# Attention softmax: the row maximum and the exponent's bias computed by one Vector instruction per score block, on negated scores

A Trainium2 kernel in raw Bass, reviewed for correctness before it was run.

## The reference

~~~python
import numpy as np
import jax
import jax.numpy as jnp
def _softmax(x, axis=-1):
    return jax.nn.softmax(x, axis=axis)
def _gelu(x):
    return jax.nn.gelu(x, approximate=True)
def _silu(x):
    return jax.nn.silu(x)
def _sigmoid(x):
    return jax.nn.sigmoid(x)
def _layernorm(x, axis=-1, eps=1e-05):
    m = jnp.mean(x, axis=axis, keepdims=True)
    v = jnp.var(x, axis=axis, keepdims=True)
    return (x - m) / jnp.sqrt(v + eps)
def _scatter_add(tgt, idx, src, axis=0):
    return tgt.at[idx].add(src)
def _segment_sum(src, seg, n):
    return jax.ops.segment_sum(src, seg, n)
kernel_name = 'mk_flamingo_gated_d1_seqx_r4_1268f4'
def setup_inputs(seed: int=0):
    np.random.seed(seed)
    _w = jnp.asarray
    def _rec_inputs():
        import jax
        import jax.numpy as jnp
        _rk = jax.random.key(seed)
        x = 0.002226 + 0.9996 * jax.random.normal(jax.random.fold_in(_rk, 1), (32, 112, 256), jnp.float32)
        _lenS = 112 - jax.random.randint(jax.random.fold_in(_rk, 7), (32,), 0, max(1, 112 // 4) + 1, jnp.int32)
        _lenS2 = 375 - jax.random.randint(jax.random.fold_in(_rk, 8), (32,), 0, max(1, 375 // 4) + 1, jnp.int32)
        _ctx_1024P = jax.random.normal(jax.random.fold_in(_rk, 11), (32, 16, 256), jnp.float32)
        _ctx_1024c = jax.random.dirichlet(jax.random.fold_in(_rk, 511), 0.3 * jnp.ones((16,), jnp.float32), (32, 375))
        _ctx_1024t = jnp.einsum('bsk,bkd->bsd', _ctx_1024c, _ctx_1024P)
        _ctx_1024t = _ctx_1024t * jax.lax.rsqrt(jnp.mean(jnp.square(_ctx_1024t)) + 1e-12) * 0.953939
        ctx_1024 = -0.000125008 + 0.999885 * (_ctx_1024t + 0.3 * jax.random.normal(jax.random.fold_in(_rk, 611), (32, 375, 256), jnp.float32))
        _g = jax.random.normal(jax.random.fold_in(_rk, 9001), (2, 1), jnp.float32)
        _g = jnp.sign(_g) * jnp.maximum(jnp.abs(_g), 1.0) + (_g == 0) * 1.0
        g_xattn = _g[0]
        g_ffn = _g[1]
        return (x, ctx_1024, g_xattn, g_ffn)
    x, ctx_1024, g_xattn, g_ffn = _rec_inputs()
    def _L0_xattn_setup():
        import jax, jax.numpy as jnp
        import numpy as np
        EPS = 1e-05
        def layer_norm(x, g, b):
            mu = jnp.mean(x, axis=-1, keepdims=True)
            var = jnp.var(x, axis=-1, keepdims=True)
            return (x - mu) * jax.lax.rsqrt(var + EPS) * g + b
        key = jax.random.key(seed)
        ks = jax.random.split(key, 8)
        dim, heads, dim_head = (256, 16, 64)
        inner = heads * dim_head
        b, n, m = (8, 1024, 64)
        s = dim ** (-0.5)
        return {'x': jax.random.normal(ks[0], (b, n, dim), jnp.float32), 'latents': jax.random.normal(ks[1], (b, m, dim), jnp.float32), 'ln_m_g': jnp.ones((dim,), jnp.float32), 'ln_m_b': jnp.zeros((dim,), jnp.float32), 'ln_l_g': jnp.ones((dim,), jnp.float32), 'ln_l_b': jnp.zeros((dim,), jnp.float32), 'Wq': jax.random.normal(ks[2], (dim, inner), jnp.float32) * s, 'Wkv': jax.random.normal(ks[3], (dim, 2 * inner), jnp.float32) * s, 'Wout': jax.random.normal(ks[4], (inner, dim), jnp.float32) * s}
    _L0_xattn_all = _L0_xattn_setup()
    _L0_xattn_in = {k: v for k, v in _L0_xattn_all.items() if k in ('ln_m_g', 'ln_m_b', 'ln_l_g', 'ln_l_b', 'Wq', 'Wkv', 'Wout')}
    del _L0_xattn_all
    def _L0_ffn_setup():
        import jax, jax.numpy as jnp
        import numpy as np
        TOP_K = 2
        key = jax.random.key(seed)
        ks = jax.random.split(key, 6)
        B, S, D, F, E = (2, 512, 256, 1024, 8)
        sd = 1.0 / np.sqrt(D)
        sf = 1.0 / np.sqrt(F)
        return {'x': jax.random.normal(ks[0], (B, S, D), jnp.float32), 'gate_w': jax.random.normal(ks[1], (D, E), jnp.float32) * sd, 'w1': jax.random.normal(ks[2], (E, D, F), jnp.float32) * sd, 'b1': jax.random.normal(ks[3], (E, F), jnp.float32) * 0.01, 'w2': jax.random.normal(ks[4], (E, F, D), jnp.float32) * sf, 'b2': jax.random.normal(ks[5], (E, D), jnp.float32) * 0.01}
    _L0_ffn_all = _L0_ffn_setup()
    _L0_ffn_in = {k: v for k, v in _L0_ffn_all.items() if k in ('gate_w', 'w1', 'b1', 'w2', 'b2')}
    del _L0_ffn_all
    return {'x': x, 'ctx_1024': ctx_1024, 'g_xattn': g_xattn, 'g_ffn': g_ffn, 'L0_xattn_ln_m_g': _L0_xattn_in['ln_m_g'], 'L0_xattn_ln_m_b': _L0_xattn_in['ln_m_b'], 'L0_xattn_ln_l_g': _L0_xattn_in['ln_l_g'], 'L0_xattn_ln_l_b': _L0_xattn_in['ln_l_b'], 'L0_xattn_Wq': _L0_xattn_in['Wq'], 'L0_xattn_Wkv': _L0_xattn_in['Wkv'], 'L0_xattn_Wout': _L0_xattn_in['Wout'], 'L0_ffn_gate_w': _L0_ffn_in['gate_w'], 'L0_ffn_w1': _L0_ffn_in['w1'], 'L0_ffn_b1': _L0_ffn_in['b1'], 'L0_ffn_w2': _L0_ffn_in['w2'], 'L0_ffn_b2': _L0_ffn_in['b2']}
def reference(x, ctx_1024, g_xattn, g_ffn, L0_xattn_ln_m_g, L0_xattn_ln_m_b, L0_xattn_ln_l_g, L0_xattn_ln_l_b, L0_xattn_Wq, L0_xattn_Wkv, L0_xattn_Wout, L0_ffn_gate_w, L0_ffn_w1, L0_ffn_b1, L0_ffn_w2, L0_ffn_b2):
    import jax
    import jax.numpy as jnp
    def _L0_xattn_ref(x, latents, ln_m_g, ln_m_b, ln_l_g, ln_l_b, Wq, Wkv, Wout):
        import jax, jax.numpy as jnp
        import numpy as np
        EPS = 1e-05
        def layer_norm(x, g, b):
            mu = jnp.mean(x, axis=-1, keepdims=True)
            var = jnp.var(x, axis=-1, keepdims=True)
            return (x - mu) * jax.lax.rsqrt(var + EPS) * g + b
        heads, dim_head = (16, 64)
        scale = dim_head ** (-0.5)
        x = layer_norm(x, ln_m_g, ln_m_b)
        lat = layer_norm(latents, ln_l_g, ln_l_b)
        b, m, _ = lat.shape
        q = lat @ Wq
        kv_input = jnp.concatenate([x, lat], axis=1)
        kv = kv_input @ Wkv
        k, v = jnp.split(kv, 2, axis=-1)
        def split_heads(t):
            return t.reshape(t.shape[0], t.shape[1], heads, dim_head).transpose(0, 2, 1, 3)
        q, k, v = (split_heads(q), split_heads(k), split_heads(v))
        dots = jnp.einsum('bhid,bhjd->bhij', q, k) * scale
        attn = jax.nn.softmax(dots, axis=-1)
        out = jnp.einsum('bhij,bhjd->bhid', attn, v)
        out = out.transpose(0, 2, 1, 3).reshape(b, m, heads * dim_head)
        return out @ Wout
    def _L0_ffn_ref(x, gate_w, w1, b1, w2, b2):
        import jax, jax.numpy as jnp
        import numpy as np
        TOP_K = 2
        B, S, D = x.shape
        T = B * S
        xf = x.reshape(T, D)
        gate_scores = jax.nn.softmax(xf @ gate_w, axis=-1)
        topk_scores, topk_idx = jax.lax.top_k(gate_scores, TOP_K)
        topk_scores = topk_scores / jnp.sum(topk_scores, axis=-1, keepdims=True)
        h = jax.nn.gelu(jnp.einsum('td,edf->etf', xf, w1) + b1[:, None, :], approximate=False)
        y = jnp.einsum('etf,efd->etd', h, w2) + b2[:, None, :]
        tok = jnp.arange(T)
        y_sel = y[topk_idx.T, tok[None, :]]
        out = jnp.einsum('kt,ktd->td', topk_scores.T, y_sel)
        return out.reshape(B, S, D)
    x = x + jnp.tanh(g_xattn[0]) * _L0_xattn_ref(ctx_1024, _layernorm(x, axis=-1), L0_xattn_ln_m_g, L0_xattn_ln_m_b, L0_xattn_ln_l_g, L0_xattn_ln_l_b, L0_xattn_Wq, L0_xattn_Wkv, L0_xattn_Wout)
    x = x + jnp.tanh(g_ffn[0]) * _L0_ffn_ref(_layernorm(x, axis=-1), L0_ffn_gate_w, L0_ffn_w1, L0_ffn_b1, L0_ffn_w2, L0_ffn_b2)
    return x
_drawn_inputs = setup_inputs
def setup_inputs(seed=0):
    import zlib
    import numpy as np
    out = dict(_drawn_inputs(seed))
    spreads = {'L0_xattn_ln_m_g': (1.0, 0.2),
     'L0_xattn_ln_m_b': (0.0, 0.1),
     'L0_xattn_ln_l_g': (1.0, 0.2),
     'L0_xattn_ln_l_b': (0.0, 0.1)}
    factors = {'L0_ffn_b1': 8.0, 'L0_ffn_b2': 8.0}
    for name, (base, spread) in spreads.items():
        noise = np.random.default_rng([zlib.crc32(name.encode()), seed]).standard_normal(out[name].shape)
        drawn = base * np.exp(spread * noise) if base else spread * noise
        out[name] = jnp.asarray(drawn.astype(out[name].dtype))
    for name, factor in factors.items():
        out[name] = (out[name] * factor).astype(out[name].dtype)
    return out
~~~

## The kernel before

This version passed the check below.

Parts that the change does not touch are left out, as marked.

~~~python
import concourse.bass as bass
from concourse import mybir
from contextlib import ExitStack
F32 = mybir.dt.float32
F32R = mybir.dt.float32r
F16 = mybir.dt.float16
I32 = mybir.dt.int32
U32 = mybir.dt.uint32
ALU = mybir.AluOpType
ACT = mybir.ActivationFunctionType
AX = mybir.AxisListType
NB, LQ, LC, D = 32, 112, 375, 256
H, DH = 16, 64
LK = LC + LQ
LKP = LK + LK % 2
KD = D // 128
CT, CP = 3, LC // 3
NP = H // 2
KT = 4
INNER = H * DH
E, TOPK, F = 8, 2, 1024
EPS = 1e-5
ROWS = 256
TILES = (NB * LQ * TOPK + E * (ROWS - 1)) // ROWS
X_SCALE = 1024.0
P_SHIFT = 14 * 0.6931471805599453
V_SCALE = 2.0 ** -23
PS = 4
LAG = 4
def span(t):
    return t // NP, t % NP
STEPS = range(-3 * NP, NB * NP + 3 * NP)
PAIRS = NB * NP
# ... lines 34 to 47 left out
UNITS = [u for t in STEPS for u in units_of(t)]
UNIT_NUMBER = {u: n for n, u in enumerate(UNITS)}
def attention(nc, x, ctx_in, g_x, ln_m_g, ln_m_b, ln_l_g, ln_l_b, wq, wkv, wout, gate_w, x2_out, xn_out, top_v, top_i, ident, w1, w2, peaks):
    with ExitStack() as st:
        sb = lambda name, shape, dt=F32: st.enter_context(nc.sbuf_tensor(name, shape, dt))
        sem = lambda name: st.enter_context(nc.semaphore(name))
        bank = lambda name: st.enter_context(nc.psum_tensor(name, [128, 512], F32))
        wkv_hi = sb("wkv_hi", [128, KD, 2 * INNER], F16)
        wkv_lo = sb("wkv_lo", [128, KD, 2 * INNER], F16)
        wq_hi = sb("wq_hi", [128, KD, INNER], F16)
        wq_lo = sb("wq_lo", [128, KD, INNER], F16)
        wout_hi = sb("wout_hi", [128, NP, D], F16)
        wout_lo = sb("wout_lo", [128, NP, D], F16)
        gate_sb = sb("gate_sb", [128, KD, E])
        affine = sb("affine", [128, 4, KD])
# ... lines 63 to 69 left out
        scale_i = sb("att_scale_i", [128, 2, 4], I32)
        scale = scale_i[:, 0].bitcast(F32)
        inverse = scale_i[:, 1].bitcast(F32)
        undo = sb("att_undo", [128, 6])
        ctx_sb = sb("ctx_sb", [128, 2, CT, D])
        x_sb = sb("x_sb", [128, 2, D])
        norm_sb = sb("norm_sb", [128, CT + 1, D])
        stats = sb("stats", [128, CT + 1, 6])
        moments = sb("moments", [128, CT + 1, 2])
        rstd = sb("rstd", [128, 2, CT + 1])
        half = sb("half", [128, CT + 1])
        eps = sb("eps", [128, CT + 1])
        kv_f = sb("kv_f", [128, KD, LKP])
        kv_hi = sb("kv_hi", [128, 2, KD, LKP], F16)
        kv_lo = sb("kv_lo", [128, 2, KD, LKP], F16)
        q_hi = sb("q_hi", [128, NP, LQ], F32R)
        q_lo = sb("q_lo", [128, NP, LQ], F32R)
        k_hi = sb("k_hi", [128, NP, LKP], F32R)
        k_lo = sb("k_lo", [128, NP, LKP], F32R)
        v_sb = sb("v_sb", [128, 2, KT, H, 2, DH], F16)
        p_f = sb("p_f", [128, 2, 2, 512])
        p_parts = sb("p_parts", [128, PS, 2, 2, 512], F16)
        pt_sb = sb("pt_sb", [128, PS, 16 * LQ + 16], F16)
        neg_max = sb("neg_max", [128, 2, 4])
        shift = sb("shift", [128, 2, 4])
        row_sum = sb("row_sum", [128, 4, 4])
        inv_sum = sb("inv_sum", [128, 4, 4])
        o_sum = sb("o_sum", [128, 2, 4, DH])
        o_f = sb("o_f", [128, 2, 4, DH])
        o_parts = sb("o_parts", [128, 2, 2, INNER], F16)
        ot_sb = sb("ot_sb", [128, 2, 16 * LQ + 16], F16)
        res_sb = sb("res_sb", [128, 2, D])
        x2_sb = sb("x2_sb", [128, 2, D])
        xn_sb = sb("xn_sb", [128, 2, D])
        stats2 = sb("stats2", [128, 6])
        moments2 = sb("moments2", [128, 2])
        rstd2 = sb("rstd2", [128, 2])
        xnt_sb = sb("xnt_sb", [128, KD, LQ])
        logits_sb = sb("logits_sb", [128, E])
        max_v = sb("max_v", [128, 8])
        max_i = sb("max_i", [128, 8], U32)
        w_part = sb("w_part", [128, 2, 512])
        scores_ps = [bank(f"scores_ps{n}") for n in range(4)]
        proj_ps = [bank("proj_ps0"), bank("proj_ps1")]
        pv_ps = bank("pv_ps")
        tail_ps = bank("tail_ps")
        w_loaded = sem("w_loaded"); wq_loaded = sem("wq_loaded"); wout_loaded = sem("wout_loaded"); small_loaded = sem("small_loaded")
        part_loaded = sem("part_loaded"); peak_done = sem("peak_done"); set_up = sem("set_up"); tanh_done = sem("tanh_done")
        scale_step = sem("scale_step"); peaks_moved = sem("att_peaks_moved"); scales_ready = sem("att_scales_ready")
        w_high = sem("att_w_high"); w_ready = sem("w_ready"); v_cleared = sem("v_cleared")
        ctx_loaded = [sem("ctx_loaded0"), sem("ctx_loaded1")]
        res_loaded = [sem("res_loaded0"), sem("res_loaded1")]
        stats_done = sem("stats_done"); moments_done = sem("moments_done"); pool_step = sem("pool_step")
        norm_done = sem("norm_done")
        proj_done = sem("proj_done")
        kq_high = sem("kq_high"); kq_low = sem("kq_low"); v_high = sem("v_high"); v_low = sem("v_low")
        kv_affine = sem("kv_affine"); kvhi_done = sem("kvhi_done"); kvlo_done = sem("kvlo_done")
        scores_done = sem("scores_done"); max_done = sem("max_done"); bias_done = sem("bias_done"); exp_done = sem("exp_done")
        p_high = sem("p_high"); p_low = sem("p_low"); p_moved = [sem(f"p_moved{n}") for n in range(PS)]
        pv_done = sem("pv_done"); inv_done = sem("inv_done"); o_summed = sem("o_summed"); o_scaled = sem("o_scaled"); o_high = sem("o_high"); o_low = sem("o_low")
        o_moved = [sem("o_moved0"), sem("o_moved1")]
        out_done = sem("out_done"); x2_done = sem("x2_done"); stats2_done = sem("stats2_done"); rstd2_done = sem("rstd2_done")
        xn_done = sem("xn_done"); xnt_done = sem("xnt_done"); xnt_copied = sem("xnt_copied"); logits_done = sem("logits_done")
        logits_copied = sem("logits_copied"); top_done = sem("top_done"); stored = [sem("stored0"), sem("stored1")]
        block = st.enter_context(nc.Block())
        v_flat = v_sb[:, :, :, :, :, :].rearrange("p a b c e d -> p (a b c e d)").bitcast(F32)
        stage = v_flat[:, 0:KD * 2 * INNER].rearrange("p (k n) -> p k n", k=KD)
        stage_q = v_flat[:, KD * 2 * INNER:KD * 3 * INNER].rearrange("p (k n) -> p k n", k=KD)
        stage_out = v_flat[:, KD * 3 * INNER:KD * 3 * INNER + NP * D].rearrange("p (j n) -> p j n", j=NP)
        def unit_ready(kind, index):
            n = UNIT_NUMBER[kind, index]
            return n + 1, proj_ps[n % 2]
        def kq_count(kind, index):
            if kind == "K":
                b, j = span(index)
                return 10 * b + j + 1 + (1 if j >= 4 else 0)
            b, h = index // 2, index % 2
            return 10 * b + (5 if h == 0 else 10)
        def out_batch(t, step):
            b, j = span(t - step)
            return b if j == 0 and is_batch(b) else None
        POOL_BASE, POOL_COUNT = 7 + PS + 2, 4
# ... lines 152 to 154 left out
        def _(sp):
# ... lines 156 to 162 left out
            for n, a in enumerate((ln_m_g, ln_m_b, ln_l_g, ln_l_b)):
                sp.dma_start(affine[:, n, :], a.rearrange("(k p) -> p k", p=128), allow_slow_non_contiguous=True).then_inc(small_loaded, 16)
            sp.dma_start(tanh_g[:, :], g_x.partition_broadcast(128)).then_inc(small_loaded, 16)
            sp.dma_start(gate_sb[:, :, :], gate_w.rearrange("(k p) e -> p k e", p=128)).then_inc(small_loaded, 16)
# ... lines 167 to 169 left out
            for t in STEPS:
                b, j = span(t)
                for p in (t - 2, t - 1):
                    if t % 2 == 1 or not is_pair(p):
                        continue
                    s = p % PS
                    sp.wait_ge(p_low, 2 * p + 2)
                    if p >= PS:
                        sp.wait_ge(pv_done, p - PS + 1)
# ... lines 179 to 215 left out
        def _(pool):
# ... lines 217 to 219 left out
            pool.affine_select(out=ident[:, :], in_=ident[:, :], compare_op=ALU.not_equal, fill=1.0, base=0,
                               pattern=[[-1, 128]], channel_multiplier=1).then_inc(pool_step, 1)
            pool.memset(kv_f[:, :, LK:LKP], 0.0).then_inc(pool_step, 1)
            pool.memset(ones[:, :], 1.0).then_inc(pool_step, 1)
            pool.memset(moments[:, :, :], 1.0).then_inc(pool_step, 1)
# ... lines 225 to 227 left out
            for s in range(PS):
                pool.memset(p_parts[0:LQ, s, :, :, LK:512], 0.0).then_inc(pool_step, 1)
            pool.memset(pt_sb[:, :, 16 * LQ:], 0.0).then_inc(pool_step, 1)
            pool.memset(ot_sb[:, :, 16 * LQ:], 0.0).then_inc(pool_step, 1)
            pool.wait_ge(pool_step, POOL_BASE)
            pool.sem_inc(set_up, 1)
            def p_low_of(p):
                for h in range(2):
                    pool.wait_ge(p_high, 2 * p + h + 1)
                    pool.tensor_tensor(p_parts[0:LQ, p % PS, h, 1, 0:LK], p_f[0:LQ, p % 2, h, 0:LK], p_parts[0:LQ, p % PS, h, 0, 0:LK], ALU.subtract).then_inc(p_low, 1)
            def o_low_of(g):
                b, n = g // 4, g % 4
                pool.wait_ge(o_high, g + 1)
                pool.tensor_tensor(o_parts[0:LQ, b % 2, 1, 4 * DH * n:4 * DH * (n + 1)], o_f[0:LQ, g % 2].rearrange("p h d -> p (h d)"),
                                   o_parts[0:LQ, b % 2, 0, 4 * DH * n:4 * DH * (n + 1)], ALU.subtract).then_inc(o_low, 1)
            for t in STEPS:
                b, j = span(t)
# ... lines 245 to 247 left out
                if t % 2 == 0 and 0 <= g < PAIRS // 2:
                    pool.wait_ge(o_summed, g + 1)
                    pool.wait_ge(inv_done, g + 1)
                    if g >= 2:
                        pool.wait_ge(o_high, g - 1)
                    pool.tensor_tensor(o_f[0:LQ, g % 2], o_sum[0:LQ, g % 2], inv_sum[0:LQ, g % 4, :, None].broadcast_to((LQ, 4, DH)), ALU.mult).then_inc(o_scaled, 1)
                if t % 2 == 0 and is_pair(t - 1):
                    p_low_of(t - 1)
# ... lines 256 to 285 left out
                    pool.wait_ge(v_cleared, 1)
                if t == -1:
                    pool.wait_ge(w_ready, 4)
                    pool.wait_ge(kvlo_done, 4)
                    pool.wait_ge(pool_step, subtracted(2))
                    pool.memset(v_sb[96:128, 1, KT - 1], 0.0).then_inc(v_cleared, 1)
                    pool.wait_ge(v_cleared, 2)
                ob = out_batch(t, NP + 15)
                if ob is not None:
                    pool.wait_ge(stats2_done, 2 * ob + 2)
                    pool.tensor_tensor(rstd2[0:LQ, 0:1], moments2[0:LQ, 1:2], eps[0:LQ, 0:1], ALU.add).then_inc(rstd2_done, 1)
                    pool.wait_ge(rstd2_done, 2 * ob + 1)
                    pool.tensor_tensor(rstd2[0:LQ, 1:2], rstd2[0:LQ, 0:1], half[0:LQ, 0:1], ALU.pow).then_inc(rstd2_done, 1)
        @block.scalar
        def _(act):
            act.wait_ge(small_loaded, 16 * 6)
            act.activation(tanh_g[:, :], tanh_g[:, :], ACT.Tanh).then_inc(tanh_done, 1)
            act.wait_ge(scales_ready, 1)
            for k in range(KD):
                act.activation(wkv_hi[:, k], stage[:, k], ACT.Copy, scale=scale[:, 0:1]).then_inc(w_high, 1)
            def exponential(p, h):
                if h == 0:
                    act.wait_ge(bias_done, p + 1)
                    if p >= 2:
                        act.wait_ge(p_low, 2 * (p - 2) + 2)
                n = 2 * (p % 2) + h
                act.activation(p_f[0:LQ, p % 2, h, 0:LK], scores_ps[n][0:LQ, 0:LK], ACT.Exp, bias=shift[0:LQ, p // 2 % 2, n:n + 1],
                               accum_out=row_sum[0:LQ, p // 2 % 4, n:n + 1]).then_inc(exp_done, 1)
            def p_high_of(p):
                if p >= PS:
                    act.wait_ge(p_moved[p % PS], 16 * (p // PS))
                for h in range(2):
                    act.wait_ge(exp_done, 2 * p + h + 1)
                    act.activation(p_parts[0:LQ, p % PS, h, 0, 0:LK], p_f[0:LQ, p % 2, h, 0:LK], ACT.Copy).then_inc(p_high, 1)
            for t in STEPS:
                b, j = span(t)
                qb = b if j == 0 else b + 1
                if t == -NP - 2:
                    act.activation(wq_hi[:, :, :], stage_q, ACT.Copy, scale=scale[:, 1:2]).then_inc(w_high, 1)
                    act.activation(wout_hi[:, :, :], stage_out, ACT.Copy, scale=scale[:, 2:3]).then_inc(w_high, 1)
                if t == 0:
                    act.wait_ge(set_up, 2)
                if j in (0, 4) and is_batch(qb):
                    n = 1 if j == 0 else 0
                    done, ps = unit_ready("Q", 2 * qb + n)
                    act.wait_ge(proj_done, done)
                    act.activation(q_hi[:, 4 * n:4 * n + 4], ps[:, 0:4 * LQ].rearrange("p (m q) -> p m q", m=4), ACT.Copy,
                                   scale=undo[:, 0:1]).then_inc(kq_high, 1)
                if t % 2 == 0 and is_pair(t - 1):
                    p_high_of(t - 1)
# ... lines 336 to 351 left out
                if is_pair(t + NP):
# ... lines 353 to 356 left out
                    if b in (-1, 0) and j == 0:
                        act.wait_ge(v_cleared, b + 2)
                    act.activation(v_sb[0:rows, (b + 1) % 2, c, 8 * half_:8 * half_ + 8, 0], ps[0:rows, :].rearrange("p (n d) -> p n d", d=DH),
                                   ACT.Copy, scale=V_SCALE).then_inc(v_high, 1)
                g = (t - LAG - 2) // 2
                if t % 2 == 0 and 0 <= g < PAIRS // 2:
                    ob, n = g // 4, g % 4
                    act.wait_ge(o_scaled, g + 1)
                    if n == 0 and ob >= 2:
                        act.wait_ge(o_moved[ob % 2], 16 * (ob // 2))
                    act.activation(o_parts[0:LQ, ob % 2, 0, 4 * DH * n:4 * DH * (n + 1)], o_f[0:LQ, g % 2].rearrange("p h d -> p (h d)"), ACT.Copy).then_inc(o_high, 1)
                if t % 2 == 0 and is_pair(t):
                    exponential(t, 1)
# ... lines 370 to 372 left out
        def _(dve):
# ... lines 374 to 379 left out
            def weight_scales():
                flat = lambda a: a.rearrange("p k n -> p (k n)")
                dve.wait_ge(small_loaded, 16 * 6)
                dve.tensor_reduce(peak[:, 3:4], affine[:, 0:4:2, :], AX.XY, ALU.max, apply_absolute_value=True)
                dve.tensor_reduce(peak[:, 4:5], affine[:, 1:4:2, :], AX.XY, ALU.max, apply_absolute_value=True)
                dve.wait_ge(w_loaded, 32)
                dve.tensor_reduce(peak[:, 0:1], flat(stage), AX.X, ALU.max, apply_absolute_value=True)
                dve.wait_ge(wq_loaded, 16)
                dve.tensor_reduce(peak[:, 1:2], flat(stage_q), AX.X, ALU.max, apply_absolute_value=True)
                dve.wait_ge(wout_loaded, 16)
                then(dve.tensor_reduce(peak[:, 2:3], flat(stage_out), AX.X, ALU.max, apply_absolute_value=True))
                dve.sem_inc(peaks_moved, 1)
                dve.wait_ge(peaks_moved, 2)
                then(dve.tensor_reduce(peak_t[:, :], tail_ps[0:5, 0:128], AX.X, ALU.max))
                then(dve.tensor_scalar(peak_diag[:, :], ident[0:5, 0:5], peak_t[:, :], None, ALU.mult))
                dve.sem_inc(peaks_moved, 1)
                dve.wait_ge(peaks_moved, 4)
                then(dve.tensor_copy(peak_e[:, :], tail_ps[:, 128:133]))
                then(dve.scalar_tensor_tensor(out=peak_e[:, 3:4], in0=peak_e[:, 3:4], scalar=16.0, in1=peak_e[:, 4:5], op0=ALU.mult, op1=ALU.add))
                then(dve.tensor_scalar(exponent[:, 0], peak_e[:, 0:4].bitcast(I32), 23, None, ALU.arith_shift_right))
                then(dve.tensor_scalar(exponent[:, 1], exponent[:, 0], -1.0, 268.0, ALU.mult, ALU.add))
                then(dve.tensor_scalar(exponent[:, 2], exponent[:, 1], 156.0, None, ALU.min))
                then(dve.tensor_scalar(exponent[:, 3], exponent[:, 2], -1.0, 254.0, ALU.mult, ALU.add))
                then(dve.tensor_scalar(scale_i[:, :, :], exponent[:, 2:4], float(2 ** 23), None, ALU.mult))
                dve.sem_inc(scales_ready, 1)
                then(dve.tensor_scalar(affine[:, :, :].rearrange("p a k -> p (a k)"), affine[:, :, :].rearrange("p a k -> p (a k)"), scale[:, 3:4], None, ALU.mult))
                then(dve.tensor_tensor(undo[:, 2:3], inverse[:, 3:4], inverse[:, 0:1], ALU.mult))
                then(dve.tensor_scalar(undo[:, 3:4], undo[:, 2:3], inverse[:, 2:3], 1.0 / V_SCALE, ALU.mult, ALU.mult))
                then(dve.tensor_scalar(undo[:, 4:5], undo[:, 2:3], inverse[:, 3:4], float(DH) ** -0.5, ALU.mult, ALU.mult))
                then(dve.tensor_scalar(undo[:, 0:1], undo[:, 4:5], inverse[:, 1:2], None, ALU.mult))
                dve.wait_ge(tanh_done, 1)
                then(dve.tensor_scalar(undo[:, 1:2], undo[:, 3:4], tanh_g[:, :], None, ALU.mult))
                dve.sem_inc(scales_ready, 1)
            def split_kv_weights():
                for k in range(KD):
                    dve.wait_ge(w_high, k + 1)
                    dve.scalar_tensor_tensor(out=wkv_lo[:, k], in0=stage[:, k], scalar=scale[:, 0:1], in1=wkv_hi[:, k], op0=ALU.mult, op1=ALU.subtract).then_inc(w_ready, 1)
            def split_q_weights():
                dve.wait_ge(w_high, 3)
                dve.scalar_tensor_tensor(out=wq_lo[:, :, :], in0=stage_q, scalar=scale[:, 1:2], in1=wq_hi[:, :, :], op0=ALU.mult, op1=ALU.subtract).then_inc(w_ready, 1)
            def split_out_weights():
                dve.wait_ge(w_high, 4)
                dve.scalar_tensor_tensor(out=wout_lo[:, :, :], in0=stage_out, scalar=scale[:, 2:3], in1=wout_hi[:, :, :], op0=ALU.mult, op1=ALU.subtract).then_inc(w_ready, 1)
            def maximum(p, h):
                n = 2 * (p % 2) + h
                dve.wait_ge(scores_done, 2 * p + h + 1)
                dve.tensor_reduce(neg_max[0:LQ, p // 2 % 2, n:n + 1], scores_ps[n][0:LQ, 0:LK], AX.X, ALU.max, negate=True).then_inc(max_done, 1)
            def bias(p):
                n = 2 * (p % 2)
                dve.wait_ge(max_done, 2 * p + 2)
                dve.tensor_scalar(shift[0:LQ, p // 2 % 2, n:n + 2], neg_max[0:LQ, p // 2 % 2, n:n + 2], P_SHIFT, None, ALU.add).then_inc(bias_done, 1)
            for t in STEPS:
                b, j = span(t)
                nb = b + 2
                if t == -3 * NP + 2:
                    weight_scales()
                if t == -NP - 3:
                    split_kv_weights()
                if t == -NP + 2:
                    split_q_weights()
                if t == -2:
                    split_out_weights()
                qb = b if j == 0 else b + 1
                if j in (0, 4) and is_batch(qb):
                    n = 1 if j == 0 else 0
                    done, ps = unit_ready("Q", 2 * qb + n)
                    dve.wait_ge(kq_high, kq_count("Q", 2 * qb + n))
                    dve.scalar_tensor_tensor(out=q_lo[:, 4 * n:4 * n + 4], in0=ps[:, 0:4 * LQ].rearrange("p (m q) -> p m q", m=4), scalar=undo[:, 0:1],
                                             in1=q_hi[:, 4 * n:4 * n + 4].bitcast(F32), op0=ALU.mult, op1=ALU.subtract).then_inc(kq_low, 1)
                if t % 2 == 0 and is_pair(t):
                    maximum(t, 0)
                    maximum(t, 1)
                    maximum(t + 1, 0)
                    bias(t)
                    maximum(t + 1, 1)
                    bias(t + 1)
                if is_pair(t + NP):
                    done, ps = unit_ready("K", t + NP)
                    dve.wait_ge(kq_high, kq_count("K", t + NP))
                    dve.tensor_tensor(k_lo[:, j], ps[:, 0:LKP], k_hi[:, j].bitcast(F32), ALU.subtract).then_inc(kq_low, 1)
                    done, ps = unit_ready("V", t + NP)
                    dve.wait_ge(v_high, t + NP + 1)
                    c, half_ = j % KT, j // KT
                    rows = 128 if c < KT - 1 else LKP - 128 * (KT - 1)
                    v_of = lambda a: v_sb[0:rows, (b + 1) % 2, c, 8 * half_:8 * half_ + 8, a]
                    dve.scalar_tensor_tensor(out=v_of(1), in0=ps[0:rows, :].rearrange("p (n d) -> p n d", d=DH), scalar=V_SCALE, in1=v_of(0),
                                             op0=ALU.mult, op1=ALU.subtract).then_inc(v_low, 1)
                if j in (2, 4) and is_batch(nb):
                    k = (j - 2) // 2
                    done, ps = unit_ready("T", 2 * nb + k)
                    dve.wait_ge(proj_done, done)
                    if nb >= 1:
                        dve.wait_ge(kvlo_done, 2 * nb + k - 1)
                    dve.tensor_scalar(kv_f[:, k, 0:LC], ps[:, 0:LC], affine[:, 0, k:k + 1], affine[:, 1, k:k + 1], ALU.mult, ALU.add)
                    dve.tensor_scalar(kv_f[:, k, LC:LK], ps[:, LC:LK], affine[:, 2, k:k + 1], affine[:, 3, k:k + 1], ALU.mult, ALU.add).then_inc(kv_affine, 1)
                nb = b + 3
                if j == 0 and is_batch(nb):
# ... lines 477 to 482 left out
                if ob is not None:
# ... lines 484 to 486 left out
                    if ob >= 2:
                        dve.wait_ge(stored[s], 32 * (ob // 2))
                    dve.scalar_tensor_tensor(out=x2_sb[0:LQ, s], in0=tail_ps[0:LQ, 0:D], scalar=undo[0:LQ, 1:2], in1=res_sb[0:LQ, s],
                                             op0=ALU.mult, op1=ALU.add).then_inc(x2_done, 1)
                    dve.wait_ge(x2_done, ob + 1)
# ... lines 492 to 500 left out
                if t % 2 == 1 and 0 <= g < PAIRS // 2:
                    dve.wait_ge(exp_done, 4 * g + 4)
                    dve.reciprocal(inv_sum[0:LQ, g % 4], row_sum[0:LQ, g % 4]).then_inc(inv_done, 1)
                    dve.wait_ge(pv_done, 2 * g + 2)
                    if g >= 2:
                        dve.wait_ge(o_scaled, g - 1)
                    dve.tensor_reduce(o_sum[0:LQ, g % 2], pv_ps[0:LQ, :].rearrange("p (h a d) -> p h d a", h=4, a=2), AX.X, ALU.add).then_inc(o_summed, 1)
                if j == 1 and is_batch(nb):
                    dve.wait_ge(stats_done, (CT + 1) * (nb + 1))
# ... lines 510 to 515 left out
                if j == 5 and is_batch(b):
                    dve.wait_ge(part_loaded, 32 * (b + 1))
                    dve.tensor_reduce(peaks[:, b], w_part[:, :, :], AX.X, ALU.max, apply_absolute_value=True).then_inc(peak_done, 1)
                ob = out_batch(t, 3 * NP + 3)
                if ob is not None:
# ... lines 521 to 523 left out
                if ob is not None:
                    dve.wait_ge(logits_copied, ob + 1)
                    dve.max(max_v[0:LQ, :], logits_sb[0:LQ, :]).then_inc(top_done, 1)
                    dve.wait_ge(top_done, 2 * ob + 1)
                    dve.max_index(max_i[0:LQ, :], max_v[0:LQ, :], logits_sb[0:LQ, :]).then_inc(top_done, 1)
# ... lines 529 to 532 left out
        def _(pe):
# ... lines 534 to 536 left out
            pe.wait_ge(peaks_moved, 3)
            nc.tensor.matmul(tail_ps[:, 128:133], ones[0:5, :], peak_diag[:, :], start=True, stop=True).then_inc(peaks_moved, 1)
            def take(kind, index):
                n = UNIT_NUMBER[kind, index]
# ... lines 541 to 556 left out
            for t in STEPS:
                b, j = span(t)
                s1 = (b + 1) % 2
                if t % 2 == 0 and is_pair(t):
# ... lines 561 to 564 left out
                    if t >= 2:
                        pe.wait_ge(exp_done, 2 * t)
                    for p in (t, t + 1):
                        for n, (qq, kk) in enumerate(((q_hi, k_hi), (q_hi, k_lo), (q_lo, k_hi))):
                            for h in range(2):
                                rows = slice(64 * h, 64 * h + 64)
                                last = nc.tensor.matmul(scores_ps[2 * (p % 2) + h][0:LQ, 0:LKP], qq[rows, p % NP], kk[rows, p % NP], start=(n == 0), stop=(n == 2))
                                if n == 2:
                                    last.then_inc(scores_done, 1)
                if is_pair(t + NP):
                    if j == 0:
# ... lines 576 to 587 left out
                if is_pair(p):
# ... lines 589 to 595 left out
                    for h in range(2):
# ... lines 597 to 599 left out
                        for a, c in ((0, 0), (1, 0), (1, 1), (1, 2), (1, 3), (0, 1), (0, 2), (0, 3)):
                            if a == 0:
                                last = nc.tensor.matmul(pv_ps[:, at:at + 128], block_of(0, c), v_sb[:, sv, c, n].rearrange("p a d -> p (a d)"), start=(c == 0), stop=(c == KT - 1))
                            else:
                                last = nc.tensor.matmul(pv_ps[:, at:at + DH], block_of(1, c), v_sb[:, sv, c, n, 0], start=False, stop=False)
                    last.then_inc(pv_done, 1)
                ob = out_batch(t, NP + 13)
# ... lines 607 to 629 left out
                if j in (2, 4) and is_batch(b + 2):
# ... lines 631 to 634 left out
                    for n in range(CT):
                        nc.tensor.transpose(ps[:, n * CP:(n + 1) * CP], norm_sb[0:CP, n, k * 128:(k + 1) * 128], ident[0:CP, 0:CP])
                    nc.tensor.transpose(ps[:, LC:LK], norm_sb[0:LQ, CT, k * 128:(k + 1) * 128], ident[0:LQ, 0:LQ]).then_inc(proj_done, 1)
                if j in (3, 7) and is_batch(b + 1):
                    n = (j - 3) // 4
# ... lines 640 to 642 left out
                    for m in range(4):
                        i = 4 * n + m
                        last = three(ps[:, m * LQ:(m + 1) * LQ], lambda a, k: (wq_hi, wq_lo)[a][:, k, i * 128:i * 128 + 128],
                                     lambda c, k: (kv_hi, kv_lo)[c][:, s1, k, LC:LK])
                    last.then_inc(proj_done, 1)
def routed_ffn(nc, g_x, w1, b1, w2, b2, x2_in, xn_in, out, y_rows, top_v, top_i, peaks):
    NTOK = NB * TOPK
    with ExitStack() as st:
        sb = lambda name, shape, dt=F32: st.enter_context(nc.sbuf_tensor(name, shape, dt))
        sem = lambda name: st.enter_context(nc.semaphore(name))
        bank = lambda name: st.enter_context(nc.psum_tensor(name, [128, 512], F32))
        KF = F // 128
        w1_hi = sb("w1_hi", [128, KD, E, F], F16)
        w1_lo = sb("w1_lo", [128, KD, E, F], F16)
        w2_hi = sb("w2_hi", [128, KF, E, D], F16)
        w2_lo = sb("w2_lo", [128, KF, E, D], F16)
        space = sb("space", [128, NB + 4, D])
        N_HALF = 2 * TILES
        halves_of = lambda a, n: a.rearrange("p s n -> p (s n)").bitcast(F16)[:, 0:NTOK * n].rearrange("p (k b n) -> p k b n", k=TOPK, n=n)
        low_hot = halves_of(space[:, 0:NTOK // 4], 128)
        high_hot = halves_of(space[:, NTOK // 4:NB + 4], N_HALF)
# ... lines 664 to 666 left out
        GB, NG = 2, 4
        GROUPS = NB // GB
        y_in = space[:, 0:16].rearrange("p (s k b) d -> p s k b d", s=NG, k=TOPK)
        x2_sb, o_sb = (space[:, at:at + 8].rearrange("p (s b) d -> p s b d", s=NG) for at in (16, 24))
        stage = sb("stage", [128, 2, 2048])
        g_parts = stage[:, :, :].rearrange("p s n -> p (s n)").bitcast(F16).rearrange("p (s a m c n) -> p s a m c n", s=2, a=2, m=4, c=2)
        g_hi, g_lo = g_parts[:, :, 0], g_parts[:, :, 1]
        b1_rows = sb("b1_rows", [E * KF, 128])
        b1_sb = sb("b1_sb", [128, E, KF])
        b2_sb = sb("b2_sb", [128, E, D])
        xt_hi = sb("xt_hi", [128, 2, KD, ROWS], F16)
        xt_lo = sb("xt_lo", [128, 2, KD, ROWS], F16)
        ident2 = sb("ident2", [128, 128])
        peak = sb("peak", [128, 3])
# ... lines 681 to 684 left out
        scale_i = sb("scale_i", [128, 2, 3], I32)
        scale = scale_i[:, 0].bitcast(F32)
        inverse = scale_i[:, 1].bitcast(F32)
        undo = sb("undo", [128, 2])
        onehot = sb("onehot", [128, E, TOPK, NB])
        member = sb("member", [128, E, NB])
# ... lines 691 to 756 left out
        UNIT_COUNT = 4 * E
# ... lines 758 to 771 left out
        def scale_of(u):
            kind = u % 4 // 2
            return scale[:, kind:kind + 1]
        def expert(engine, t, offset):
            at = bass.ds(t(1, offset), 1) if t.i is not None else slice(t.at + offset, t.at + offset + 1)
# ... lines 777 to 811 left out
        def _(pool):
# ... lines 813 to 819 left out
            pool.iota(tile_no[:, :], pattern=[[1, TILES]], base=0, channel_multiplier=0,
                      allow_small_or_imprecise_dtypes=True).then_inc(made, 1)
            pool.iota(columns[:, :], pattern=[[1, 128]], base=0, channel_multiplier=0,
                      allow_small_or_imprecise_dtypes=True).then_inc(made, 1)
            pool.iota(token_no[:, :, :], pattern=[[0, 2], [LQ, NB // 2]], base=1, channel_multiplier=1,
                      allow_small_or_imprecise_dtypes=True).then_inc(made, 1)
            pool.iota(spare_row[:, :], pattern=[[128, 2 * TILES]], base=TOPK * NB * LQ + 1, channel_multiplier=1,
                      allow_small_or_imprecise_dtypes=True).then_inc(made, 1)
            pool.wait_ge(made, 8)
            def split_low(units):
# ... lines 830 to 857 left out
        def _(act):
            act.wait_ge(tanh_loaded, 16)
            act.activation(tanh_f[:, :], tanh_f[:, :], ACT.Tanh).then_inc(act_done, 1)
            act.wait_ge(ratio_ready, 1)
            act.activation(ratio[0:LQ, 1], ratio[0:LQ, 0], ACT.Exp).then_inc(act_done, 1)
            act.wait_ge(scales_ready, 1)
            for u in range(UNIT_COUNT):
                act.wait_ge(weights_loaded[u % 4], (u // 4 + 1) * 16)
                high = act.activation(split(u, 0), staged(u), ACT.Copy, scale=scale_of(u))
                if u % 4 == 3:
                    act.activation(staged(u), staged(u), ACT.Copy, scale=scale_of(u)).then_inc(w_high, 1)
                else:
                    high.then_inc(w_high, 1)
            def body(t):
                if t.has(1):
                    e1 = expert(act, t, 1)
                    for m in range(4):
# ... lines 875 to 877 left out
                        for c in range(2):
                            last = act.activation(g_sb[:, m % 2, c], h_ps[m][:, c * ROWS:c * ROWS + ROWS], ACT.Gelu,
                                                  bias=b1_sb[:, bass.ds(e1, 1), m * 2 + c:m * 2 + c + 1].rearrange("p o c -> p (o c)"), scale=undo[:, 0:1])
                        last.then_inc(gelu_done, 1)
            tiles(act, body)
        @block.vector
        def _(dve):
# ... lines 885 to 897 left out
            L = slice(0, LQ)
# ... lines 899 to 995 left out
            def split_hidden(t, m):
                s = (t.at + 1) % 2
                dve.wait_ge(gelu_done, t(4, 4 + m + 1))
                if t.at >= 1:
                    dve.wait_ge(y_done, t(1))
                dve.tensor_scalar(g_hi[:, s, m], g_sb[:, m % 2], scale[:, 2:3], None, ALU.mult).then_inc(g_high, 1)
                dve.wait_ge(g_high, t(4, 4 + m + 1))
                dve.scalar_tensor_tensor(out=g_lo[:, s, m], in0=g_sb[:, m % 2], scalar=scale[:, 2:3], in1=g_hi[:, s, m], op0=ALU.mult, op1=ALU.subtract).then_inc(g_ready, 1)
            def body(t):
                if t.has(1):
# ... lines 1006 to 1037 left out
        def _(pe):
# ... lines 1039 to 1042 left out
            pe.wait_ge(peaks_moved, 3)
            nc.tensor.matmul(small_ps[:, 384:387], ones[0:3, :], peak_diag[:, :], start=True, stop=True).then_inc(peaks_moved, 1)
            pe.wait_ge(counted, 1)
            rows = member[0:LQ, :, :].rearrange("p e b -> p (e b)")
            nc.tensor.matmul(small_ps[0:LQ, 0:E * NB], before_me[0:LQ, 0:LQ], rows, start=True, stop=True)
            nc.tensor.matmul(small_ps[0:LQ, E * NB:2 * E * NB], ones[0:LQ, 0:LQ], rows, start=True, stop=True).then_inc(counted, 1)
            for k in range(TOPK):
                for h in range(2):
# ... lines 1051 to 1060 left out
            PARTS = ((0, 0), (0, 1), (1, 0))
# ... lines 1062 to 1100 left out
def program(nc, x, ctx, g_x, g_f, ln_m_g, ln_m_b, ln_l_g, ln_l_b, wq, wkv, wout, gate_w, w1, b1, w2, b2, out):
    dram = lambda name, shape: nc.dram_tensor(name, shape, F32).ap()
# ... lines 1103 to 1105 left out
    with ExitStack() as st:
        top_v = st.enter_context(nc.sbuf_tensor("top_v", [128, NB, TOPK], F32))
        top_i = st.enter_context(nc.sbuf_tensor("top_i", [128, NB, TOPK], U32))
        peaks = st.enter_context(nc.sbuf_tensor("peaks", [128, NB, 2], F32))
        with ExitStack() as inner:
            ident = inner.enter_context(nc.sbuf_tensor("ident", [128, 128], F32))
            attention(nc, x, ctx, g_x, ln_m_g, ln_m_b, ln_l_g, ln_l_b, wq, wkv, wout, gate_w, x2_dram, xn_dram, top_v, top_i, ident, w1, w2, peaks)
        routed_ffn(nc, g_f, w1, b1, w2, b2, x2_dram, xn_dram, out, y_rows, top_v, top_i, peaks)
_INS = ['x', 'ctx_1024', 'g_xattn', 'g_ffn', 'L0_xattn_ln_m_g', 'L0_xattn_ln_m_b', 'L0_xattn_ln_l_g', 'L0_xattn_ln_l_b',
        'L0_xattn_Wq', 'L0_xattn_Wkv', 'L0_xattn_Wout', 'L0_ffn_gate_w', 'L0_ffn_w1', 'L0_ffn_b1', 'L0_ffn_w2', 'L0_ffn_b2']
_OUTS = [((NB, LQ, D), 'float32')]
def kernel(**inputs):
# ... lines 1118 to 1123 left out
    for name in _INS:
        a = _np.ascontiguousarray(inputs[name])
        arrays[f"in_{name}_dram"] = a
        args.append(nc.dram_tensor(f"in_{name}_dram", a.shape, _mybir.dt.from_np(a.dtype), kind="ExternalInput").ap())
    for i, (shape, dtype) in enumerate(_OUTS):
        dt = _mybir.dt.from_np(_np.dtype(dtype))
        args.append(nc.dram_tensor(f"out_{i}_dram", shape, dt, kind="ExternalOutput").ap())
# ... lines 1131 to 1135 left out
~~~

## The change

The Vector engine used to reduce each score block to a negated maximum and then add `P_SHIFT` in a second instruction behind a wait. The new version negates the query scale, so that PSUM holds minus the scores. One `tensor_scalar` per block then adds `P_SHIFT` and takes the running minimum through `accum_out`, which gives `P_SHIFT - max` directly. The exponential undoes the sign with `scale=-1.0` and waits for its own head's shift instead of for the whole pair.

~~~diff
--- before.py
+++ after.py
@@ -89,9 +89,9 @@
         v_sb = sb("v_sb", [128, 2, KT, H, 2, DH], F16)
         p_f = sb("p_f", [128, 2, 2, 512])
         p_parts = sb("p_parts", [128, PS, 2, 2, 512], F16)
         pt_sb = sb("pt_sb", [128, PS, 16 * LQ + 16], F16)
-        neg_max = sb("neg_max", [128, 2, 4])
+        passed = sb("passed", [128, LK], F16)
         shift = sb("shift", [128, 2, 4])
         row_sum = sb("row_sum", [128, 4, 4])
         inv_sum = sb("inv_sum", [128, 4, 4])
         o_sum = sb("o_sum", [128, 2, 4, DH])
@@ -123,9 +123,9 @@
         norm_done = sem("norm_done")
         proj_done = sem("proj_done")
         kq_high = sem("kq_high"); kq_low = sem("kq_low"); v_high = sem("v_high"); v_low = sem("v_low")
         kv_affine = sem("kv_affine"); kvhi_done = sem("kvhi_done"); kvlo_done = sem("kvlo_done")
-        scores_done = sem("scores_done"); max_done = sem("max_done"); bias_done = sem("bias_done"); exp_done = sem("exp_done")
+        scores_done = sem("scores_done"); shift_done = sem("shift_done"); exp_done = sem("exp_done")
         p_high = sem("p_high"); p_low = sem("p_low"); p_moved = [sem(f"p_moved{n}") for n in range(PS)]
         pv_done = sem("pv_done"); inv_done = sem("inv_done"); o_summed = sem("o_summed"); o_scaled = sem("o_scaled"); o_high = sem("o_high"); o_low = sem("o_low")
         o_moved = [sem("o_moved0"), sem("o_moved1")]
         out_done = sem("out_done"); x2_done = sem("x2_done"); stats2_done = sem("stats2_done"); rstd2_done = sem("rstd2_done")
@@ -303,14 +303,13 @@
             act.wait_ge(scales_ready, 1)
             for k in range(KD):
                 act.activation(wkv_hi[:, k], stage[:, k], ACT.Copy, scale=scale[:, 0:1]).then_inc(w_high, 1)
             def exponential(p, h):
-                if h == 0:
-                    act.wait_ge(bias_done, p + 1)
-                    if p >= 2:
-                        act.wait_ge(p_low, 2 * (p - 2) + 2)
+                act.wait_ge(shift_done, 2 * p + h + 1)
+                if h == 0 and p >= 2:
+                    act.wait_ge(p_low, 2 * (p - 2) + 2)
                 n = 2 * (p % 2) + h
-                act.activation(p_f[0:LQ, p % 2, h, 0:LK], scores_ps[n][0:LQ, 0:LK], ACT.Exp, bias=shift[0:LQ, p // 2 % 2, n:n + 1],
+                act.activation(p_f[0:LQ, p % 2, h, 0:LK], scores_ps[n][0:LQ, 0:LK], ACT.Exp, bias=shift[0:LQ, p // 2 % 2, n:n + 1], scale=-1.0,
                                accum_out=row_sum[0:LQ, p // 2 % 4, n:n + 1]).then_inc(exp_done, 1)
             def p_high_of(p):
                 if p >= PS:
                     act.wait_ge(p_moved[p % PS], 16 * (p // PS))
@@ -404,9 +403,9 @@
                 dve.sem_inc(scales_ready, 1)
                 then(dve.tensor_scalar(affine[:, :, :].rearrange("p a k -> p (a k)"), affine[:, :, :].rearrange("p a k -> p (a k)"), scale[:, 3:4], None, ALU.mult))
                 then(dve.tensor_tensor(undo[:, 2:3], inverse[:, 3:4], inverse[:, 0:1], ALU.mult))
                 then(dve.tensor_scalar(undo[:, 3:4], undo[:, 2:3], inverse[:, 2:3], 1.0 / V_SCALE, ALU.mult, ALU.mult))
-                then(dve.tensor_scalar(undo[:, 4:5], undo[:, 2:3], inverse[:, 3:4], float(DH) ** -0.5, ALU.mult, ALU.mult))
+                then(dve.tensor_scalar(undo[:, 4:5], undo[:, 2:3], inverse[:, 3:4], -float(DH) ** -0.5, ALU.mult, ALU.mult))
                 then(dve.tensor_scalar(undo[:, 0:1], undo[:, 4:5], inverse[:, 1:2], None, ALU.mult))
                 dve.wait_ge(tanh_done, 1)
                 then(dve.tensor_scalar(undo[:, 1:2], undo[:, 3:4], tanh_g[:, :], None, ALU.mult))
                 dve.sem_inc(scales_ready, 1)
@@ -419,16 +418,13 @@
                 dve.scalar_tensor_tensor(out=wq_lo[:, :, :], in0=stage_q, scalar=scale[:, 1:2], in1=wq_hi[:, :, :], op0=ALU.mult, op1=ALU.subtract).then_inc(w_ready, 1)
             def split_out_weights():
                 dve.wait_ge(w_high, 4)
                 dve.scalar_tensor_tensor(out=wout_lo[:, :, :], in0=stage_out, scalar=scale[:, 2:3], in1=wout_hi[:, :, :], op0=ALU.mult, op1=ALU.subtract).then_inc(w_ready, 1)
-            def maximum(p, h):
+            def shifted_minimum(p, h):
                 n = 2 * (p % 2) + h
                 dve.wait_ge(scores_done, 2 * p + h + 1)
-                dve.tensor_reduce(neg_max[0:LQ, p // 2 % 2, n:n + 1], scores_ps[n][0:LQ, 0:LK], AX.X, ALU.max, negate=True).then_inc(max_done, 1)
-            def bias(p):
-                n = 2 * (p % 2)
-                dve.wait_ge(max_done, 2 * p + 2)
-                dve.tensor_scalar(shift[0:LQ, p // 2 % 2, n:n + 2], neg_max[0:LQ, p // 2 % 2, n:n + 2], P_SHIFT, None, ALU.add).then_inc(bias_done, 1)
+                dve.tensor_scalar(passed[0:LQ, :], scores_ps[n][0:LQ, 0:LK], P_SHIFT, None, ALU.add, ALU.min,
+                                  accum_out=shift[0:LQ, p // 2 % 2, n:n + 1]).then_inc(shift_done, 1)
             for t in STEPS:
                 b, j = span(t)
                 nb = b + 2
                 if t == -3 * NP + 2:
@@ -446,14 +442,11 @@
                     dve.wait_ge(kq_high, kq_count("Q", 2 * qb + n))
                     dve.scalar_tensor_tensor(out=q_lo[:, 4 * n:4 * n + 4], in0=ps[:, 0:4 * LQ].rearrange("p (m q) -> p m q", m=4), scalar=undo[:, 0:1],
                                              in1=q_hi[:, 4 * n:4 * n + 4].bitcast(F32), op0=ALU.mult, op1=ALU.subtract).then_inc(kq_low, 1)
                 if t % 2 == 0 and is_pair(t):
-                    maximum(t, 0)
-                    maximum(t, 1)
-                    maximum(t + 1, 0)
-                    bias(t)
-                    maximum(t + 1, 1)
-                    bias(t + 1)
+                    for p in (t, t + 1):
+                        for h in range(2):
+                            shifted_minimum(p, h)
                 if is_pair(t + NP):
                     done, ps = unit_ready("K", t + NP)
                     dve.wait_ge(kq_high, kq_count("K", t + NP))
                     dve.tensor_tensor(k_lo[:, j], ps[:, 0:LKP], k_hi[:, j].bitcast(F32), ALU.subtract).then_inc(kq_low, 1)
~~~

## The check

The check is the build for the chip, then a run in the instruction-level simulator with its race detector on. The run must end, and the outputs must be finite and agree with the reference within bounds. The ways it can end:

A. it passes
B. a data race: two accesses to the same memory (SBUF, PSUM or DRAM) that nothing orders, a PSUM bank conflict among them
C. a semaphore race: a wait that different increments can meet, or an increment or clear that is not ordered with a wait and can change what the wait sees
D. deadlock or hang: instructions wait on each other for ever, whether the build finds the cycle, the simulator stops, or the run times out
E. NaN or inf turns up in an output or on the way
F. wrong values: finite, but they differ from the reference by more than the check allows
G. a read of memory that was never written or still holds another tile's data, or an access out of bounds
H. the build refuses the kernel: no space, an operand or instruction that the hardware rules do not allow, or a check of the builder such as low-precision accumulation
I. the chip stops the program with an error

## The review, before the run

**Sign and value.** `-float(DH) ** -0.5` parses as `-(64 ** -0.5)`, which is -0.125. It enters `undo[:, 4:5]`, then `undo[:, 0:1]`, the scale of both `q_hi` and `q_lo`. All three score products are therefore negated. `undo[:, 3:4]` and the tail's `undo[:, 1:2]` derive from column 2, so they keep their sign. K uses no undo factor, since `k_lo` is `ps - k_hi`. The minimum of `-s + P_SHIFT` is `P_SHIFT - max(s)`, and `Exp(-1.0 * (-s) + shift)` is the old exponent. Safe.

**Sensitivity to the accumulator.** `shift` is common to a row and also enters `row_sum`, so it cancels in normalisation. Rounding through F16 would move a shift near 10 by under 0.01, and the peak of p stays near 2^14. The values in `passed` are of order 10, so F16 does not overflow. The range `0:LK` excludes the padding column.

**`shift_done` counts.** Each even step with `is_pair(t)` issues (t,0), (t,1), (t+1,0), (t+1,1), and `PAIRS` is 256, so pairs are whole. Increment 2p+h+1 belongs to (p,h), which matches `act.wait_ge(shift_done, 2 * p + h + 1)`. One engine increments, in order, so no other increment can satisfy the wait.

**Score banks.** ACT opens bank n only after the Vector read of that bank has completed. While ACT reads bank 0, Vector may read bank 1, which is a separate `[128, 512]` F32 tensor. The PE rewrites after `pe.wait_ge(exp_done, 2 * t)`. That covers both readers, because each exponential follows its Vector read.

**Reuse of `shift`.** A slot returns four pairs later. Vector then waits on `scores_done`, which followed `exp_done >= 2t`, so the earlier exponential has read the slot. Safe.

**Deadlock.** No new cross-engine wait points backwards, and the `p_low` wait at h == 0 is unchanged. Releasing head 0 earlier only loosens the schedule.

**Lost self-waits.** The removed `max_done` waits also ordered Vector against itself. Visible same-engine reads keep their own waits (`x2_done`, `top_done`, `stats_done`). Across steps, `scores_done` still carries the order through `exp_done` and `shift_done`.

**`passed`: least trusted place for a race.** Four consecutive Vector instructions write the same buffer with no wait between them, and nobody reads it. Across steps, the `exp_done` to `scores_done` chain orders the writes. Within a step, only the engine's FIFO does. The old kernel already relied on that FIFO. `kv_f[:, k, 0:LC]` is published by the increment of the following instruction. In the FFN, an ACT copy reads `staged(u)` and the next one overwrites it without a wait. A same-engine write after write should be accepted on the same basis, though no visible line shows that exact case on Vector.

**Builder.** `scalar2=None` with `op1=ALU.min` and `accum_out` uses op1 as the reduction. The visible code has no earlier use of this form, so it is the other doubtful point. The F32 `accum_out` and the min operator should not trip a low-precision accumulation check. There is one PSUM input and an SBUF output, and both shapes are `[112, 487]`.

**Space and alignment.** The visible attention tensors total about 200 KB per partition. The Trainium skill's SBUF page leaves about 208 KiB (212,992 bytes) usable, so replacing 32 bytes by 974 fits. The row of 974 bytes is 2 modulo 4, and the F32 `shift` is allocated next. An unpadded allocator would misalign it. The old sizes, such as the 24 bytes of `att_undo`, show no hand padding ahead of the large tensors, so the allocator very probably rounds up.

**Names and reads.** No visible line still uses `neg_max`, `max_done` or `bias_done`. Each `shift` column is written before it is read.

Chances: A 76, B 9, C 1, D 1, E 1, F 3, G 1, H 7, I 1.

Forecast: A

## The result

The version failed with a data race.

~~~text
RaceCondition: Single-core race (core 0)
WRITE(passed) without proper synchronization with prior op WRITE(passed) which is DVE instruction #75, but this WRITE is only synchronized with DVE instructions through #72.
Prior Instruction I-8098 : DVE TensorScalarPtr wait:S[scores_done]>=1 out=[dt.float16@passed_set:[[487, 112], [1, 487]], dt.float32@shift_set:[[8, 112], [1, 1]]] in=[dt.float32@scores_ps0_set:[[512, 112], [1, 487]], 9.704060527839234] op0=AluOpType.add reverse0=False op1=AluOpType.min reverse1=False apply_transpose=False is_tensor_scalar_addr=False is_scalar_tensor_tensor=False is_tensor_tensor_scan=False negate_second_output=False  update:S[shift_done]++1
Current Instruction I-8100 : DVE TensorScalarPtr wait:S[scores_done]>=2 out=[dt.float16@passed_set:[[487, 112], [1, 487]], dt.float32@shift_set+1:[[8, 112], [1, 1]]] in=[dt.float32@scores_ps1_set:[[512, 112], [1, 487]], 9.704060527839234] op0=AluOpType.add reverse0=False op1=AluOpType.min reverse1=False apply_transpose=False is_tensor_scalar_addr=False is_scalar_tensor_tensor=False is_tensor_tensor_scan=False negate_second_output=False  update:S[shift_done]++1
~~~

## The repair

A later version passed the same check. Against the failing version:

~~~diff
--- before.py
+++ after.py
@@ -84,19 +84,19 @@
         kv_lo = sb("kv_lo", [128, 2, KD, LKP], F16)
         q_hi = sb("q_hi", [128, NP, LQ], F32R)
         q_lo = sb("q_lo", [128, NP, LQ], F32R)
         k_hi = sb("k_hi", [128, NP, LKP], F32R)
         k_lo = sb("k_lo", [128, NP, LKP], F32R)
         v_sb = sb("v_sb", [128, 2, KT, H, 2, DH], F16)
         p_f = sb("p_f", [128, 2, 2, 512])
         p_parts = sb("p_parts", [128, PS, 2, 2, 512], F16)
         pt_sb = sb("pt_sb", [128, PS, 16 * LQ + 16], F16)
-        passed = sb("passed", [128, LK], F16)
+        passed = sb("passed", [128, 4, LK], F16)
         shift = sb("shift", [128, 2, 4])
         row_sum = sb("row_sum", [128, 4, 4])
         inv_sum = sb("inv_sum", [128, 4, 4])
         o_sum = sb("o_sum", [128, 2, 4, DH])
         o_f = sb("o_f", [128, 2, 4, DH])
         o_parts = sb("o_parts", [128, 2, 2, INNER], F16)
         ot_sb = sb("ot_sb", [128, 2, 16 * LQ + 16], F16)
         res_sb = sb("res_sb", [128, 2, D])
         x2_sb = sb("x2_sb", [128, 2, D])
@@ -416,19 +416,19 @@
             def split_q_weights():
                 dve.wait_ge(w_high, 3)
                 dve.scalar_tensor_tensor(out=wq_lo[:, :, :], in0=stage_q, scalar=scale[:, 1:2], in1=wq_hi[:, :, :], op0=ALU.mult, op1=ALU.subtract).then_inc(w_ready, 1)
             def split_out_weights():
                 dve.wait_ge(w_high, 4)
                 dve.scalar_tensor_tensor(out=wout_lo[:, :, :], in0=stage_out, scalar=scale[:, 2:3], in1=wout_hi[:, :, :], op0=ALU.mult, op1=ALU.subtract).then_inc(w_ready, 1)
             def shifted_minimum(p, h):
                 n = 2 * (p % 2) + h
                 dve.wait_ge(scores_done, 2 * p + h + 1)
-                dve.tensor_scalar(passed[0:LQ, :], scores_ps[n][0:LQ, 0:LK], P_SHIFT, None, ALU.add, ALU.min,
+                dve.tensor_scalar(passed[0:LQ, n], scores_ps[n][0:LQ, 0:LK], P_SHIFT, None, ALU.add, ALU.min,
                                   accum_out=shift[0:LQ, p // 2 % 2, n:n + 1]).then_inc(shift_done, 1)
             for t in STEPS:
                 b, j = span(t)
                 nb = b + 2
                 if t == -3 * NP + 2:
                     weight_scales()
                 if t == -NP - 3:
                     split_kv_weights()
                 if t == -NP + 2:
~~~

## Which parts matter

Each of these was run through the same check:

- only the part of the repair at lines 93 to 93 (from `passed = sb("passed", [128, LK], F16)`) of the failing version: was refused by the build ("AssertionError: tensor_scalar free size mismatch: AP[0] has 1948 elements per partition, AP[1] has 487 elements per partition /   line 1105, in program: attention(nc, x, ctx, g_x, ln_m_g, ln_m_b, ln_l_g, ln_l_b, wq, wkv, wout, gate_w, x2_dram, xn_dram, top_v, top_i, ident, w1, w2, peaks) /   line 371, in attention: @block.vector")
- only the part of the repair at lines 425 to 425 (from `dve.tensor_scalar(passed[0:LQ, :], scores_ps[n][0:LQ, 0:LK], P_SHIFT, `) of the failing version: was refused by the build ("AssertionError: tensor_scalar free size mismatch: AP[0] has 1 elements per partition, AP[1] has 487 elements per partition /   line 1105, in program: attention(nc, x, ctx, g_x, ln_m_g, ln_m_b, ln_l_g, ln_l_b, wq, wkv, wout, gate_w, x2_dram, xn_dram, top_v, top_i, ident, w1, w2, peaks) /   line 371, in attention: @block.vector")

## Why

The fault is one scratch buffer behind four unordered writes. The declaration `passed = sb("passed", [128, LK], F16)` gives a single slot. `shifted_minimum` sends every full-width result there with `dve.tensor_scalar(passed[0:LQ, :], ...)`. Each even step that has a pair calls it four times in a row, for `p in (t, t + 1)` and `h in range(2)`.

The only wait in front of each write is `dve.wait_ge(scores_done, 2 * p + h + 1)`. The PE raises `scores_done` after the last matmul of each score block. Within a step the PE's matmul loop does not wait for the Vector engine between blocks. So `scores_done` reaching 2 says that the second block is in PSUM. It says nothing about whether the first Vector write has landed.

The message can be counted out. The prior instruction waits for `S[scores_done]>=1`, so 2p + h + 1 = 1, which gives p = 0, h = 0 in step t = 0. The current one waits for `>=2`, which is p = 0, h = 1. Both write `passed_set:[[487, 112], [1, 487]]`, the same bytes. Their `accum_out` columns differ (`shift_set` and `shift_set+1`), and the complaint is about `passed` alone. The tool knows the second write to be ordered only through DVE instruction #72, while the first is #75. The engine's issue order is not accepted as ordering here. Which semaphore gave it #72 is not settled by what is shown.

The old `maximum` had no such overlap. It wrote only one column of `neg_max` per call, with a different `n` for each of the four.

The repair gives `passed` four slots and writes `passed[0:LQ, n]` with `n = 2 * (p % 2) + h`. Since t is even, the four calls use n = 0, 1, 2, 3, so no two writes of one step overlap.

The slots return two pairs later, and that reuse is ordered. Before the matmuls of step t the PE executes `pe.wait_ge(exp_done, 2 * t)`. Each exponential in turn waits for `shift_done` of its own block, which the earlier write to that slot increments. The Vector wait on `scores_done` therefore follows the old write.

Both lines are needed, but the partial runs do not test the race. Each part alone was refused by the build for a size mismatch. The new declaration with the old index has 4 × 487 = 1948 elements per partition. The old declaration with the new index has 1.

The repair removes the overlap, so it cures what the tool reported. The rest of the change was left alone and passes with the repair: the sign flip, `scale=-1.0`, the `shift_done` counts, the `accum_out` form and the earlier release of head 0. A wait on `shift_done` before each write would be another way to order one slot, at the cost of stalls; not run.

## On a chip

Probably only the checker objects. `passed` is a new name that no instruction reads, so a disordered write would change only dead bytes, while each `shift` value goes to its own column and is waited for. This rests on the code; the Trainium skill's VectorE page measures a same-engine read after write without a semaphore as unsafe, but nothing shown measures a write after write between two Vector instructions.

## The review in hindsight

The review named the cause and chose another letter. It listed four consecutive Vector writes to `passed` "with no wait between them" as the least trusted place, then closed the point with "A same-engine write after write should be accepted on the same basis".

That basis was not the same case. The two `kv_f` writes cover disjoint columns, `0:LC` and `LC:LK`, so they never collide. The `staged(u)` pair on ACT is a read followed by a write, not two writes to the same bytes. Neither shows that queue order satisfies the race detector for overlapping writes, and the review itself admitted that "no visible line shows that exact case on Vector".

The code gave a hint the other way. The old `neg_max` had a column for every `n`, and `shift` still does, so the previous kernel's four reductions never shared a destination. The new full-width output was the only one of these tensors without that index.

The checks of sign, semaphore counts, bank reuse and space were borne out by the repaired version. The doubt about the builder taking `op1=ALU.min` with `accum_out` was also cleared, since the failing version got past the build.

## What to carry to other kernels

When an instruction is replaced by one that also emits a full-width result nobody wants, treat that discarded output as a buffer like any other: list its writers and what orders each pair. The detector here reported two overlapping writes from one engine, although no instruction reads them and they sit in one queue. A wait on another engine's semaphore does not by itself order them: check whether a chain of waits leads from that increment back to the earlier write. Before relying on an accepted precedent, check that it has the same hazard on the same bytes; disjoint columns or a read followed by a write prove nothing for write after write.
